# A change to a kernel

A Trainium2 kernel in Tile. Each change is traced through the code before it is run; then its result is given, and at the end why.

## The inputs

From the reference program:

~~~python
kernel_name = 'mk_conv_preact_d2_conv_nhwc96_8543c6'
~~~

The reference program's inputs, by name, type and shape:

~~~text
x: float32 [16, 64, 64, 96]
L0_conv_W1: float32 [384, 96]
L0_conv_b1: float32 [384]
L0_conv_W2: float32 [96, 384]
L0_conv_b2: float32 [96]
L0_conv_coef: float32 [384, 3]
L1_conv_in_proj_w: float32 [384, 96]
L1_conv_conv_w: float32 [192, 1, 3, 3]
L1_conv_conv_b: float32 [192]
L1_conv_x_proj_weight: float32 [4, 38, 192]
L1_conv_dt_projs_weight: float32 [4, 192, 6]
L1_conv_dt_projs_bias: float32 [4, 192]
L1_conv_A_logs: float32 [768, 16]
L1_conv_Ds: float32 [768]
L1_conv_out_norm_w: float32 [192]
L1_conv_out_norm_b: float32 [192]
L1_conv_out_proj_w: float32 [96, 192]
~~~

## The kernel

This version passes the check below. Parts that the changes do not touch are left out, as marked.

~~~python
from contextlib import ExitStack
import numpy as np
import concourse.bass as bass
import concourse.tile as tile
from concourse import mybir
from concourse._compat import with_exitstack
F32 = mybir.dt.float32
AF = mybir.ActivationFunctionType
ALU = mybir.AluOpType
AX = mybir.AxisListType
PSUM = bass.MemoryType.PSUM
C = 96
HW = 64
L = HW * HW
UPS = 2 * HW
HB = 3
DI = 2 * C
NS = 16
ND = 4
RANK = 6
T = 1024
NT = L // T
NQ = 4
QT = T // NQ
TB = 512
GEPS = 1e-5
NEPS = 1e-5
BOTH = "natural_log_exp_and_others"
POS = 3 * 8 * 6 * NQ
SLICES = 476
PSLICES = 60
@with_exitstack
def tile_two_blocks(
    ctx: ExitStack, tc: tile.TileContext,
    x, w1, w1t, b1, w2t, b2, coef, inpt, convw, convb, xpt, dtw, alog, dsk, onw, onb, opt,
    up, down, fold, ident, gmask, pmat, bumps, out,
):
    nc = tc.nc
    B = x.shape[0]
    const = ctx.enter_context(tc.tile_pool(name="const", bufs=1))
    dram = ctx.enter_context(tc.tile_pool(name="dram", bufs=2, space=bass.MemoryType.DRAM))
    dimg = ctx.enter_context(tc.tile_pool(name="dimg", bufs=3, space=bass.MemoryType.DRAM))
    def load(src, name):
        t = const.tile(list(src.shape), F32, name=name)
        nc.sync.dma_start(out=t, in_=src)
        return t
    w1t_s = load(w1t, "w1t_s")
    b1_s = load(b1, "b1_s")
    up_s = load(up, "up_s")
    down_s = load(down, "down_s")
# ... lines 51 to 58 left out
    pmat_s = load(pmat, "pmat_s")
    zwt_s = const.tile([C, DI], F32, name="zwt_s")
    nc.sync.dma_start(out=zwt_s, in_=inpt[:, DI:2 * DI])
    one_s = const.tile([128, 1], F32, name="one_s")
    nc.gpsimd.memset(one_s, 1.0)
    eps_g = const.tile([128, 1], F32, name="eps_g")
    nc.gpsimd.memset(eps_g, GEPS)
    eps_n = const.tile([128, 1], F32, name="eps_n")
    nc.gpsimd.memset(eps_n, NEPS)
    mean_s = const.tile([128, C], F32, name="mean_s")
    nc.gpsimd.memset(mean_s, 1.0 / DI)
    w2c_s = const.tile([128, HB, C], F32, name="w2c_s")
    mt_s = const.tile([C, C], F32, name="mt_s")
    cb_s = const.tile([C, 1], F32, name="cb_s")
    wtap_s = const.tile([C, 9, DI], F32, name="wtap_s")
    pd_s = const.tile([128, 2, DI], F32, name="pd_s")
    ow_s = const.tile([128, 2, C], F32, name="ow_s")
    ob_s = const.tile([128, 2, C], F32, name="ob_s")
    with tc.tile_pool(name="setup", bufs=1) as sp, tc.tile_pool(name="setup_ps", bufs=1, space=PSUM) as spp:
        w1_r = sp.tile([128, HB, C], F32, name="w1_r")
        nc.sync.dma_start(out=w1_r, in_=w1)
        w2_r = sp.tile([128, HB, C], F32, name="w2_r")
        nc.sync.dma_start(out=w2_r, in_=w2t)
        cf = sp.tile([128, HB, 3], F32, name="cf")
        nc.sync.dma_start(out=cf, in_=coef)
        b2_r = sp.tile([C, 1], F32, name="b2_r")
        nc.sync.dma_start(out=b2_r, in_=b2)
        w2c1 = sp.tile([128, HB, C], F32, name="w2c1")
        cv = sp.tile([128, HB], F32, name="cv")
# ... lines 88 to 93 left out
        m_ps = spp.tile([C, C], F32, name="m_ps")
# ... lines 95 to 97 left out
        cb_ps = spp.tile([C, 1], F32, name="cb_ps")
# ... lines 99 to 101 left out
        inx = sp.tile([C, DI], F32, name="inx")
        nc.sync.dma_start(out=inx, in_=inpt[:, 0:DI])
        cw = sp.tile([C, 9, DI], F32, name="cw")
# ... lines 105 to 109 left out
        dsk_r = sp.tile([128, 2, ND], F32, name="dsk_r")
        nc.sync.dma_start(out=dsk_r, in_=dsk)
        dsum = sp.tile([128, 2], F32, name="dsum")
        nc.vector.tensor_reduce(dsum, dsk_r, AX.X, ALU.add)
        nc.vector.memset(dsum[0:64, 1:2], 1.0)
        on_r = sp.tile([128, 2, 2], F32, name="on_r")
        nc.sync.dma_start(out=on_r[:, :, 0], in_=onw)
        nc.sync.dma_start(out=on_r[:, :, 1], in_=onb)
        op_r = sp.tile([128, 2, C], F32, name="op_r")
# ... lines 119 to 123 left out
    b16 = ctx.enter_context(tc.tile_pool(name="b16", bufs=1))
    b18 = ctx.enter_context(tc.tile_pool(name="b18", bufs=1))
    b12 = ctx.enter_context(tc.tile_pool(name="b12", bufs=1))
    b2p = ctx.enter_context(tc.tile_pool(name="b2", bufs=11))
    small = ctx.enter_context(tc.tile_pool(name="small", bufs=1))
    lin = const.tile([C, C], F32, name="lin")
    banks = []
    def bank(shape, name):
        return banks[-1].tile(shape, F32, name=name, tag="bank")
    def piece(shape, name):
        return b2p.tile(shape, F32, name=name, tag="piece")
    def norm(xt):
        s = small.tile([C, 8], F32, name="gs")
# ... lines 137 to 145 left out
        junk8 = small.tile([C, 8], F32, name="junk8")
        nmean = small.tile([C, 1], F32, name="nmean")
        nc.scalar.activation(junk8, m_ps, AF.Identity, scale=-1.0, accum_out=nmean)
        s2 = small.tile([C, 8], F32, name="gs2")
# ... lines 150 to 160 left out
        var = small.tile([C, 1], F32, name="var")
        nc.scalar.activation(junk8, v_ps, AF.Identity, accum_out=var)
        rg = small.tile([C, 1], F32, name="rg")
        nc.scalar.activation(var, var, AF.Ln, bias=eps_g[0:C])
        nc.scalar.activation(rg, var, AF.Exp, scale=-0.5)
        nb = small.tile([C, 1], F32, name="nb")
        yield
        nc.vector.tensor_mul(nb, nmean, rg)
        yield
        return rg, nb
    def front(mi):
        x_c = x[mi].rearrange("h c w -> c h w")
        x_h = x[mi]
        made = image[mi] = {
            "xs": dimg.tile([3, 128, L], F32, name="xs_d"),
            "z": dimg.tile([DI, L], F32, name="z_d"),
            "x1": dimg.tile([C, L], F32, name="x1_d"),
        }
        xt = b16.tile([C, L], F32, name="xt", tag="b16")
        nc.scalar.dma_start(out=xt.rearrange("c (h w) -> c h w", w=HW), in_=x_c)
        for _ in range(4):
            yield
        rg, nb = yield from norm(xt)
        nc.scalar.activation(lin, mt_s, AF.Identity, scale=rg)
        k_ps = bank([C, 1], "k_ps")
        nc.tensor.matmul(k_ps, lhsT=mt_s, rhs=nb, start=True, stop=True)
        yield
        shift = small.tile([C, 1], F32, name="shift")
        nc.vector.tensor_add(shift, k_ps, cb_s)
        nc.vector.tensor_add(lin, lin, ident_s[0:C, 0:C])
        yield
        s_d = dram.tile([UPS, C, HW], F32, name="s_d")
        def fetch_x(cg):
            xr = []
            for i in range(2):
                t = piece([128, 8, HW], "xr")
                for a in range(2):
                    c0 = 48 * a + 16 * cg + 8 * i
                    nc.sync.dma_start(out=t[64 * a:64 * a + 64], in_=x_h[:, c0:c0 + 8, :])
                xr.append(t)
            return xr
        for p0 in range(0, UPS, 32):
            t1 = b18.tile([HW, 32, C], F32, name="t1", tag="b18")
            t2 = b12.tile([UPS, 32, C], F32, name="t2", tag="b12")
            xr = fetch_x(0)
            for _ in range(3):
                yield
            for cg in range(3):
                u_ps = [bank([HW, 16, 32], "u_ps") for _ in range(2)]
                for k in range(16):
                    for a in range(2):
                        on = slice(64 * a, 64 * a + 64)
                        nc.tensor.matmul(
                            u_ps[a][:, k, :], lhsT=xr[k // 8][on, k % 8, :], rhs=up_s[on, p0:p0 + 32],
                            start=True, stop=True,
                        )
                    if k == 7:
                        yield
                if cg < 2:
                    xr = fetch_x(cg + 1)
                yield
                for a in range(2):
                    c0 = 48 * a + 16 * cg
                    nc.scalar.copy(t1[:, :, c0:c0 + 16].rearrange("w p c -> w c p"), u_ps[a])
                    yield
            def widen(g):
                ps = bank([C, 4, UPS], "xu_ps")
                for p in range(4):
                    nc.tensor.matmul(
                        ps[:, p, :], lhsT=t1[:, 4 * g + p, :], rhs=up_s[0:HW, :], start=True, stop=True
                    )
                return ps
            def normed(ps):
                xu = piece([C, 4, UPS], "xu")
                nc.scalar.activation(xu, ps, AF.Identity, scale=rg, bias=nb)
                return xu
            xu_ps = widen(0)
            yield
            xu = normed(xu_ps)
            yield
            o_last = None
            for g in range(8):
                h_ps, hsq = [None] * HB, [None] * HB
                for j in range(HB + 1):
                    if j:
                        hsq[j - 1] = piece([128, 4 * UPS], "hsq")
                        nc.scalar.activation(hsq[j - 1], h_ps[j - 1], AF.Square, bias=b1_s[:, j - 1:j])
                    elif o_last is not None:
                        nc.scalar.copy(*o_last)
                    if j < HB:
                        h_ps[j] = bank([128, 4 * UPS], "h_ps")
                        nc.tensor.matmul(
                            h_ps[j], lhsT=w1t_s[:, 128 * j:128 * (j + 1)],
                            rhs=xu.rearrange("c p q -> c (p q)"), start=True, stop=True,
                        )
                    elif g < 7:
                        xu_ps = widen(g + 1)
                    yield
                o_ps = bank([UPS, 4, C], "o_ps")
                for p in range(4):
                    if p == 2:
                        yield
                    for j in range(HB):
                        nc.tensor.matmul(
                            o_ps[:, p, :], lhsT=hsq[j][:, UPS * p:UPS * (p + 1)], rhs=w2c_s[:, j, :],
                            start=(j == 0), stop=(j == HB - 1),
                        )
                    if p == 1 and g < 7:
                        xu_next = normed(xu_ps)
                row = 4 * g
                o_last = t2[:, row:row + 4, :], o_ps
                if g < 7:
                    xu = xu_next
                yield
            nc.scalar.copy(*o_last)
            yield
            d_ps, sd = {}, {}
            for cg in range(3 + 2):
                if cg < 3:
                    d_ps[cg] = bank([128, 8, HW], "d_ps")
                    for k in range(8):
                        for e in range(4):
                            nc.tensor.matmul(
                                d_ps[cg][32 * e:32 * e + 32, k, :], lhsT=t2[:, :, 32 * cg + 8 * e + k], rhs=down_s,
                                start=True, stop=True,
                            )
                if cg - 2 in sd:
                    for e in range(4):
                        c0 = 32 * (cg - 2) + 8 * e
                        nc.sync.dma_start(out=s_d[p0:p0 + 32, c0:c0 + 8, :], in_=sd[cg - 2][32 * e:32 * e + 32])
                if cg - 1 in d_ps:
                    sd[cg - 1] = piece([128, 8, HW], "sd")
                    nc.scalar.copy(sd[cg - 1], d_ps.pop(cg - 1))
                yield
        s = [
            b12.tile([UPS, C, 32], F32, name="s0", tag="b12"), b18.tile([UPS, C, 32], F32, name="s1", tag="b18")
        ]
        for _ in range(2):
            yield
        for i in range(2):
            nc.scalar.dma_start(out=s[i], in_=s_d[:, :, 32 * i:32 * i + 32])
        for _ in range(8):
            yield
        x1 = xt
        x1v = x1.rearrange("c (h w) -> c w h", w=HW)
        done = None
        for j0 in range(0, HW + 8, 8):
            if done is not None:
                nc.scalar.activation(x1v[:, j0 - 8:j0, :], done, AF.Identity, bias=shift)
            if j0 < HW:
                done = bank([C, 8, HW], "e_ps")
                nc.tensor.matmul(
                    done, lhsT=lin, rhs=x1v[:, j0:j0 + 8, :], start=True, stop=False, skip_group_check=True
                )
                for j in range(8):
                    nc.tensor.matmul(
                        done[:, j, :], lhsT=s[j0 // 32][:, :, (j0 + j) % 32], rhs=down_s, start=False, stop=True,
                        skip_group_check=True,
                    )
            yield
        nc.scalar.dma_start(out=made["x1"], in_=x1)
        rg, nb = yield from norm(x1)
        xgp = b18.tile([C, HW + 2, HW + 2], F32, name="xgp", tag="b18")
        for edge in (xgp[:, 0, :], xgp[:, HW + 1, :], xgp[:, 1:HW + 1, 0], xgp[:, 1:HW + 1, HW + 1]):
            nc.vector.memset(edge, 0.0)
        for t in range(8):
            nc.scalar.activation(
                xgp[:, 8 * t + 1:8 * t + 9, 1:HW + 1],
                x1[:, TB * t:TB * t + TB].rearrange("c (h w) -> c h w", w=HW), AF.Identity, scale=rg, bias=nb,
            )
            yield
        for i, n, tiles, both in ((0, 128, 8, 0), (1, 64, 4, 4)):
            col = b16.tile([128, tiles * TB], F32, name="col", tag="b16")
            parts = [(n * k, t0) for k, t0 in enumerate((0, both)[:128 // n])]
            turned = None
            def turn(t, row, z):
                nc.scalar.copy(
                    col.rearrange("c (w h) -> c h w", w=HW)[:, 8 * t:8 * t + 8, :],
                    row.rearrange("c (h w) -> c h w", w=HW),
                )
                for p, t0 in parts:
                    cols = slice(TB * (t + t0), TB * (t + t0) + TB)
                    nc.sync.dma_start(out=made["xs"][2 * i, 0:n, cols], in_=row[p:p + n])
                    nc.sync.dma_start(out=made["z"][128 * i:128 * i + n, cols], in_=z[p:p + n])
            for t in range(tiles):
                c_ps = bank([128, 8, HW], "c_ps")
                for tap in range(9):
                    dy, dx = divmod(tap, 3)
                    for p, t0 in parts:
                        h0 = 8 * (t + t0) + dy
                        nc.tensor.matmul(
                            c_ps[p:p + n], lhsT=wtap_s[:, tap, 128 * i:128 * i + n],
                            rhs=xgp[:, h0:h0 + 8, dx:dx + HW], start=(tap == 0), stop=(tap == 8),
                            skip_group_check=True,
                        )
                    if tap == 2 and turned is not None:
                        turn(*turned)
                    if tap % 3 == 2 and tap < 8:
                        yield
                z_ps = bank([128, 8, HW], "z_ps")
                for p, t0 in parts:
                    h0 = 8 * (t + t0) + 1
                    nc.tensor.matmul(
                        z_ps[p:p + n], lhsT=zwt_s[:, 128 * i:128 * i + n], rhs=xgp[:, h0:h0 + 8, 1:HW + 1],
                        start=True, stop=True, skip_group_check=True,
                    )
                yield
                row, z = piece([128, TB], "row"), piece([128, TB], "z")
                nc.scalar.activation(row, c_ps.rearrange("c h w -> c (h w)"), AF.Silu, bias=convb_s[:, i:i + 1])
                nc.scalar.activation(z, z_ps.rearrange("c h w -> c (h w)"), AF.Silu)
                nc.scalar.preload_act_table_set(BOTH)
                turned = t, row, z
                yield
            turn(*turned)
            yield
            if i == 0:
                nc.scalar.dma_start(out=made["xs"][1], in_=col)
            else:
                for p, t0 in parts:
                    to = made["xs"][2, 64:128, :].rearrange("c (w h) -> c w h", h=HW)
                    nc.scalar.dma_start(
                        out=to[:, :, 8 * t0:8 * t0 + 32], in_=col[p:p + n].rearrange("c (w h) -> c w h", w=HW)
                    )
    def finish(mi):
        y_d, xs_d, z_d, x1_d = (image[mi][k] for k in ("y", "xs", "z", "x1"))
        ycol = [b18.tile([128, L], F32, name="ycol0", tag="b18"), b16.tile([64, L], F32, name="ycol1", tag="b16")]
        nc.scalar.dma_start(out=ycol[0], in_=y_d[1, 0:128, :])
        nc.scalar.dma_start(out=ycol[1], in_=y_d[1, 128:DI, :])
        def fetch_y(t):
            cols = slice(TB * t, TB * t + TB)
            y0, u0, yu = piece([128, TB], "y0"), piece([128, TB], "u0"), piece([128, TB], "yu")
            nc.sync.dma_start(out=y0, in_=y_d[0, 0:128, cols])
            nc.sync.dma_start(out=u0, in_=xs_d[0, :, cols])
            nc.sync.dma_start(out=yu[0:64], in_=y_d[0, 128:DI, cols])
            nc.sync.dma_start(out=yu[64:128], in_=xs_d[2, 0:64, cols])
            return y0, u0, yu
        ahead = fetch_y(0)
        for _ in range(6):
            yield
        tail = None
        for t in range(8):
            cols = slice(TB * t, TB * t + TB)
            y0, u0, yu = ahead
            yc, sq, yz = [], [], []
            for ob, n in ((0, 128), (1, 64)):
                oc = slice(128 * ob, 128 * ob + n)
                y_ps = bank([n, 8, HW], "yc")
                for i, (w, of) in enumerate(((pmat_s[:, 0, oc], y0), (pd_s[:, 0, oc], u0), (pd_s[:, 1, oc], yu))):
                    nc.tensor.matmul(
                        y_ps, lhsT=w, rhs=of.rearrange("c (h w) -> c h w", w=HW), start=(i == 0), stop=False
                    )
                if tail is not None:
                    tail = next(tail, None) and tail
                if ob == 1:
                    sq.append(piece([128, TB], "sq"))
                    nc.scalar.activation(sq[0], yc[0], AF.Square)
                yield
                for i in range(2):
                    nc.tensor.matmul(
                        y_ps, lhsT=pmat_s[0:128 if i == 0 else 64, i, oc],
                        rhs=ycol[i].rearrange("c (w h) -> c h w", h=HW)[:, 8 * t:8 * t + 8, :],
                        start=False, stop=(i == 1),
                    )
                if tail is not None:
                    tail = next(tail, None) and tail
                if ob == 0:
                    z0, z1, xt = piece([128, TB], "z0"), piece([64, TB], "z1"), piece([C, TB], "xt")
                    nc.sync.dma_start(out=z0, in_=z_d[0:128, cols])
                    nc.sync.dma_start(out=z1, in_=z_d[128:DI, cols])
                    nc.sync.dma_start(out=xt, in_=x1_d[:, cols])
                else:
                    yz.append(piece([128, TB], "yz"))
                    nc.vector.tensor_mul(yz[0], yc[0], z0)
                yc.append(y_ps.rearrange("c h w -> c (h w)"))
                yield
            v_ps = bank([C, TB], "v_ps")
            sq.append(piece([64, TB], "sq"))
            nc.scalar.activation(sq[1], yc[1], AF.Square)
            nc.tensor.matmul(v_ps, lhsT=mean_s, rhs=sq[0], start=True, stop=False)
            yield
            yz.append(piece([64, TB], "yz"))
            nc.vector.tensor_mul(yz[1], yc[1], z1)
            nc.tensor.matmul(v_ps, lhsT=mean_s[0:64], rhs=sq[1], start=False, stop=True)
            if t < 7:
                ahead = fetch_y(t + 1)
            yield
            r = piece([C, TB], "r")
            nc.scalar.activation(r, v_ps, AF.Ln, bias=eps_n[0:C])
            nc.scalar.activation(r, r, AF.Exp, scale=-0.5)
            o_ps = bank([C, TB], "o_ps")
            for i, n in ((0, 128), (1, 64)):
                nc.tensor.matmul(o_ps, lhsT=ow_s[0:n, i, :], rhs=yz[i], start=(i == 0), stop=(i == 1))
            yield
            e_ps = bank([C, TB], "oe_ps")
            for i, (w, of) in enumerate(((ob_s[:, 0, :], z0), (ob_s[0:64, 1, :], z1), (ident_s[0:C, 0:C], xt))):
                nc.tensor.matmul(e_ps, lhsT=w, rhs=of, start=(i == 0), stop=False)
            nc.vector.tensor_mul(r, o_ps, r)
            yield
            def end(r, e_ps, cols):
                nc.tensor.matmul(e_ps, lhsT=ident_s[0:C, 0:C], rhs=r, start=False, stop=True)
                yield True
                o = piece([C, TB], "o")
                nc.scalar.copy(o, e_ps)
                yield True
                nc.sync.dma_start(out=out[mi, :, cols], in_=o)
            tail = end(r, e_ps, cols)
        for _ in tail:
            yield
# ... lines 469 to 472 left out
    def scan():
        with ExitStack() as es:
            pj = es.enter_context(tc.tile_pool(name="sc_pj", bufs=1))
            up_ = es.enter_context(tc.tile_pool(name="sc_u", bufs=3))
            cp = es.enter_context(tc.tile_pool(name="sc_bc", bufs=5))
            p3 = es.enter_context(tc.tile_pool(name="sc_3", bufs=3))
            p4 = es.enter_context(tc.tile_pool(name="sc_4", bufs=4))
            p2 = es.enter_context(tc.tile_pool(name="sc_2", bufs=2))
            yp = es.enter_context(tc.tile_pool(name="sc_y", bufs=1))
            stp = es.enter_context(tc.tile_pool(name="sc_st", bufs=2))
            banks.append(es.enter_context(tc.tile_pool(name="b_ps", bufs=2, space=PSUM)))
            aps = es.enter_context(tc.tile_pool(name="sc_aps", bufs=2, space=PSUM))
            yps = es.enter_context(tc.tile_pool(name="sc_yps", bufs=1, space=PSUM))
            gps = es.enter_context(tc.tile_pool(name="sc_gps", bufs=1, space=PSUM))
            def project(mi, pair, lc, out):
                out["rows"] = rows = dram.tile([2, 2 * NS, T], F32, name="rows")
                out["delta"] = [dram.tile([128, T], F32, name=f"delta_d{v}") for v in range(3)]
                out["dtu"] = [dram.tile([128, T], F32, name=f"dtu_d{v}") for v in range(3)]
                xs_d = image[mi]["xs"]
                for t in range(0, T, TB):
                    u = []
                    for v in range(3):
                        uv = up_.tile([128, TB], F32, name="u")
# ... lines 496 to 499 left out
                    pp = gps.tile([128, TB], F32, name="pp", tag="g")
# ... lines 501 to 503 left out
                    pr = pj.tile([128, TB], F32, name="pr")
                    nc.scalar.activation(pr, pp, AF.Identity, bias=bumps_s)
                    for i, v in enumerate((0, 2, 1)):
                        if i == 0:
                            yield
                        s = gps.tile([128, TB], F32, name="s", tag="g")
# ... lines 510 to 516 left out
                        e = pj.tile([128, TB], F32, name="e")
                        d = pj.tile([128, TB], F32, name="d")
# ... lines 519 to 530 left out
                        dtu = pj.tile([128, TB], F32, name="dtu")
                        delta = pj.tile([128, TB], F32, name="delta")
# ... lines 533 to 538 left out
            def fetch(what, ctx, bi, e):
                v, s0, r = blocks[bi]
                t = (p4 if what == "dtu" else p3).tile([128, T], F32, name=what)
                nc.sync.dma_start(
                    out=t,
                    in_=ctx[what][v][32 * (s0 + e):32 * (s0 + e) + 32, :].unsqueeze(1).to_broadcast([32, NQ, T]),
                )
                return t
            def fetch_bc(ctx, r, j):
                got = []
                for what in range(2):
                    t = cp.tile([128, T], F32, name="bt" if what == 0 else "ct")
                    first = NS * what + NQ * j
                    nc.sync.dma_start(
                        out=t, in_=ctx["rows"][r, first:first + NQ, :].unsqueeze(0).to_broadcast([32, NQ, T])
                    )
                    got.append(t)
                return got
            ypart = {}
            def fetch_y0(lc, bi):
                y0 = yp.tile([128, 2 * QT], F32, name="y0")
                nc.sync.dma_start(out=y0, in_=ypart[lc, bi])
                return y0
# ... lines 562 to 570 left out
            def group(n, e):
                st, bi, _ = units[n]
                v, s0, r = blocks[bi]
                return 2 * steps[st][1] + r, s0 + e if v < 2 else 4 + e
            das, bs, hcs = {}, {}, {}
            def decay(n, e):
                k, g = group(n, e)
                da = aps.tile([128, T], F32, name="da")
                nc.scalar.activation(da, ops["delta", n // NQ, e], AF.Exp, scale=a_s[:, k, g, units[n][2]:units[n][2] + 1])
                das[n, e] = da
            def drive(n, e):
                b = p3.tile([128, T], F32, name="b")
                nc.gpsimd.tensor_mul(b, ops["dtu", n // NQ, e], bc[blocks[units[n][1]][2], units[n][2]][0])
                bs[n, e] = b
            def recur(n, e, out):
                st, bi, j = units[n]
                pair = steps[st][1]
                da, b = das.pop((n, e)), bs.pop((n, e))
                before = 0.0 if st % NT == 0 else states[bi][0][:, e, j:j + 1]
                if pair == 0:
                    nc.vector.tensor_tensor_scan(out, da, b, before, ALU.mult, ALU.add)
                else:
                    nc.vector.tensor_tensor_scan(out[:, ::-1], da[:, ::-1], b[:, ::-1], before, ALU.mult, ALU.add)
            def keep(n, e, h, copy):
                st, bi, j = units[n]
                if st % NT < NT - 1:
                    end = h[:, T - 1:T] if steps[st][1] == 0 else h[:, 0:1]
                    copy(states[bi][1][:, e, j:j + 1], end)
            def read_out(n):
                st, bi, j = units[n]
                _, pair, lc = steps[st]
                if j == 0:
                    ys[n // NQ] = yps.tile([128, 2, QT], F32, name="y")
# ... lines 604 to 616 left out
            def store(n):
                st, bi, _ = units[n]
                mi, pair, lc = steps[st]
                v, s0, r = blocks[bi]
                yt = yp.tile([128, 2, QT], F32, name="yt")
                nc.scalar.copy(yt, ys.pop(n // NQ))
                yield
                if pair == 0:
                    part = dram.tile([128, 2 * QT], F32, name="part", tag=f"part{lc}_{bi}")
                    ypart[lc, bi] = part
                    nc.sync.dma_start(out=part, in_=yt.rearrange("p e t -> p (e t)"))
                else:
                    g = s0 if v < 2 else 4
                    for q in range(NQ):
                        first = T * lc + QT * q
# ... lines 632 to 637 left out
            class Background:
                def __init__(self, gen, slices, positions):
                    self.gen, self.slices, self.positions, self.at, self.n = gen, slices, positions, 0, 0
                def slot(self):
                    self.at += 1
                    if self.gen is not None and self.n * self.positions < self.at * self.slices:
                        self.n += 1
                        if next(self.gen, 0) == 0:
                            self.gen = None
                def drain(self):
                    while self.gen is not None:
                        self.n += 1
                        if next(self.gen, 0) == 0:
                            self.gen = None
            nothing = Background(None, 0, 1)
            ahead_gen = behind_gen = step_gen = nothing
            def slot():
                step_gen.slot()
                (ahead_gen if ahead_gen.gen is not None else behind_gen).slot()
            for e in range(2):
                drive(0, e)
                decay(0, e)
            last = len(units) - 1
            storing = None
            for n, (st, bi, j) in enumerate(units):
                mi, pair, lc = steps[st]
                v, s0, r = blocks[bi]
                m = n // NQ
                if n % per_image == 0:
                    image[mi]["y"] = dram.tile([2, DI, L], F32, name="y_d")
                    behind_gen.drain()
                    ahead_gen = behind_gen = nothing
                    if mi + 1 < B:
                        ahead_gen = Background(front(mi + 1), SLICES, POS)
                elif n % per_image == 2 and mi > 0:
                    behind_gen = Background(finish(mi - 1), SLICES, POS)
                if j == 0:
                    if bi == 0 and st + 1 < len(steps):
                        if steps[st + 1][0] > mi:
                            ahead_gen.drain()
                        step_gen = Background(project(*steps[st + 1], ctxs[st + 1]), PSLICES, 62)
                    new = stp.tile([128, 2, NQ], F32, name="new", tag=f"st{bi}")
# ... lines 680 to 700 left out
                hc = p2.tile([128, T], F32, name="hc")
# ... lines 702 to 711 left out
                h = p2.tile([128, T], F32, name="h")
                recur(n, 1, h)
                keep(n, 1, h, nc.vector.tensor_copy)
                if n < last:
                    decay(n + 1, 1)
                if n and units[n - 1][2] == NQ - 1:
                    storing = store(n - 1)
                    next(storing)
                nc.gpsimd.tensor_mul(h, h, bc[r, j][1])
                hcs[n, 1] = h
                slot()
                if storing is not None:
                    next(storing, 0)
                    storing = None
                if bi == 2:
                    bc[1, j] = fetch_bc(ctxs[st], 1, j)
                elif bi == len(blocks) - 1 and st + 1 < len(steps):
                    bc[0, j] = fetch_bc(ctxs[st + 1], 0, j)
            read_out(last)
            for _ in store(last):
                pass
            behind_gen.drain()
            banks.pop()
    with tc.manual_schedule():
        with tc.tile_pool(name="first_ps", bufs=8, space=PSUM) as pool:
            banks.append(pool)
            for _ in front(0):
                pass
            banks.pop()
        scan()
        with tc.tile_pool(name="last_ps", bufs=8, space=PSUM) as pool:
            banks.append(pool)
            for _ in finish(B - 1):
                pass
            banks.pop()
def _low_pass(n, edge):
    r = np.zeros(n)
    lo = n // 4
    r[:lo] = 1.0
    r[n - lo + 1:] = 1.0
    r[lo] = r[n - lo] = edge
    k = np.arange(n)
    return (np.cos(2 * np.pi * (np.outer(k, k) % n) / n) @ r) / n
def _constants():
    p, j = np.arange(UPS)[:, None], np.arange(HW)[None, :]
    up = 2.0 * _low_pass(UPS, 1.0)[(p - 2 * j) % UPS]
    down = _low_pass(UPS, 0.5)[(2 * j - p) % UPS]
    c = np.arange(C)
    p128, c32 = np.arange(128), np.arange(32)
    bumps = np.zeros((128, 1))
    bumps[[2 * NS + RANK, 64 + 2 * NS + RANK]] = 1.0
    made = {
        "up": np.concatenate([up.T, up.T]),
        "down": down,
        "fold": p128[:, None] // NQ == c32[None, :],
        "ident": np.eye(128),
        "gmask": (c[:, None] // 3 == c[None, :] // 3) / (3.0 * L),
        "pmat": _blocks(np.eye(DI) - 1.0 / DI),
        "bumps": bumps,
    }
    return {k: np.ascontiguousarray(v, dtype=np.float32) for k, v in made.items()}
def _blocks(a):
    return np.stack([a[0:128], np.concatenate([a[128:], a[128:]])], axis=1)
def _layout(i):
    xpt = np.zeros((128, 2, 3, 128), np.float32)
    dtw = np.zeros((128, 2, 3, 128), np.float32)
    xw = i["L1_conv_x_proj_weight"]
    for k in range(ND):
        p, o = k // 2, 64 * (k % 2)
        rows = np.concatenate([xw[k, RANK:], xw[k, :RANK]]).T
        xpt[:, p, k % 2, o:o + 2 * NS + RANK] = rows[0:128]
        xpt[o:o + 64, p, 2, o:o + 2 * NS + RANK] = rows[128:]
        steps = np.concatenate([i["L1_conv_dt_projs_weight"][k].T, i["L1_conv_dt_projs_bias"][k][None, :]])
        at = slice(o + 2 * NS, o + 2 * NS + RANK + 1)
        dtw[at, p, k % 2, :] = steps[:, 0:128]
        dtw[at, p, 2, o:o + 64] = steps[:, 128:]
    alog = i["L1_conv_A_logs"].reshape(ND, DI // 32, 32, NQ, NQ).transpose(2, 4, 0, 1, 3)
    w1, w2 = i["L0_conv_W1"], i["L0_conv_W2"]
# ... lines 790 to 810 left out
def kernel(**inputs):
# ... lines 812 to 814 left out
    B = arrays["x"].shape[0]
    nc = bacc.Bacc("TRN2", target_bir_lowering=False, num_devices=1)
    args = {
        k: nc.dram_tensor(f"in_{k}", a.shape, mybir.dt.from_np(a.dtype), kind="ExternalInput").ap()
        for k, a in arrays.items()
    }
    args["out"] = nc.dram_tensor("out_0", (B, C, L), F32, kind="ExternalOutput").ap()
# ... lines 822 to 827 left out
~~~

## The check

Each version is built for the chip and then run in the instruction-level simulator with its race detector on. The run must end, and the outputs must be finite and agree with the reference within bounds. A version can fail by a data race, a semaphore race, a deadlock, NaN or inf, wrong values, a read of memory that it has not written, or a refusal by the build. The simulator fills memory that was never written with NaN and refuses most reads of bytes that still belong to an earlier tile. Tile gives a tile its slot at its first write; tiles of one tag take their slots in the order in which the code first writes them, while other ready work may be reordered; a deadlock over slots is found when the kernel is built. The race detector takes semaphore waits and drains, with what follows from them, as order. Queue order serves between TensorE's matmuls and transposes, except in the row-tile case below; on another engine it does not order a compute instruction's write after an earlier compute instruction's read, whatever the distance. It also counts as data races, when nothing orders them, two engines on one PSUM bank and 32-partition quadrant, reads included; two matmuls from different row tiles of one tiling mode into one bank and quadrant; and two Pool instructions in which different Q7 cores both read or both write the same 16 partitions, the cores being counted from each operand's start partition. A wait on an engine's compute instruction covers its earlier compute instructions. Most reads of SBUF or PSUM bytes last written under another tensor's name are refused, padding included.

## Change 1, to the kernel above

~~~diff
--- before.py
+++ after.py
@@ -12,7 +12,9 @@
 C = 96
 HW = 64
 L = HW * HW
-UPS = 2 * HW
+UPS = 100
+PP = 25
+PG = 5
 HB = 3
 DI = 2 * C
 NS = 16
@@ -189,7 +191,7 @@
         nc.vector.tensor_add(shift, k_ps, cb_s)
         nc.vector.tensor_add(lin, lin, ident_s[0:C, 0:C])
         yield
-        s_d = dram.tile([UPS, C, HW], F32, name="s_d")
+        s_d = dram.tile([UPS, HW, C], F32, name="s_d")
         def fetch_x(cg):
             xr = []
             for i in range(2):
@@ -199,19 +201,49 @@
                     nc.sync.dma_start(out=t[64 * a:64 * a + 64], in_=x_h[:, c0:c0 + 8, :])
                 xr.append(t)
             return xr
-        for p0 in range(0, UPS, 32):
-            t1 = b18.tile([HW, 32, C], F32, name="t1", tag="b18")
-            t2 = b12.tile([UPS, 32, C], F32, name="t2", tag="b12")
+        def widen(t1, g):
+            ps = bank([C, PG, UPS], "xu_ps")
+            for p in range(PG):
+                nc.tensor.matmul(
+                    ps[:, p, :], lhsT=t1[:, PG * g + p, :], rhs=up_s[0:HW, :], start=True, stop=True
+                )
+            return ps
+        def normed(ps):
+            xu = piece([C, PG, UPS], "xu")
+            nc.scalar.activation(xu, ps, AF.Identity, scale=rg, bias=nb)
+            return xu
+        t2 = []
+        def narrow():
+            d_ps = bank([128, PG * C], "d_ps")
+            for a in range(2):
+                nc.tensor.matmul(
+                    d_ps[64 * a:64 * a + 64], lhsT=down_s, rhs=t2[a].rearrange("q p c -> q (p c)"),
+                    start=True, stop=True, skip_group_check=True,
+                )
+            t2.clear()
+            return d_ps
+        def stow(sd, row):
+            for a in range(2):
+                nc.sync.dma_start(
+                    out=s_d[row + PG * a:row + PG * a + PG].rearrange("p j c -> j p c"),
+                    in_=sd[64 * a:64 * a + 64].rearrange("j (p c) -> j p c", c=C),
+                )
+        def keep_o(o_ps):
+            t2.append(piece([UPS, PG, C], "t2"))
+            nc.scalar.copy(t2[-1], o_ps)
+        o_last = None
+        for p0 in range(0, UPS, PP):
+            t1 = b18.tile([HW, PP, C], F32, name="t1", tag="b18")
             xr = fetch_x(0)
             for _ in range(3):
                 yield
             for cg in range(3):
-                u_ps = [bank([HW, 16, 32], "u_ps") for _ in range(2)]
+                u_ps = [bank([HW, 16, PP], "u_ps") for _ in range(2)]
                 for k in range(16):
                     for a in range(2):
                         on = slice(64 * a, 64 * a + 64)
                         nc.tensor.matmul(
-                            u_ps[a][:, k, :], lhsT=xr[k // 8][on, k % 8, :], rhs=up_s[on, p0:p0 + 32],
+                            u_ps[a][:, k, :], lhsT=xr[k // 8][on, k % 8, :], rhs=up_s[on, p0:p0 + PP],
                             start=True, stop=True,
                         )
                     if k == 7:
@@ -221,43 +253,43 @@
                 yield
                 for a in range(2):
                     c0 = 48 * a + 16 * cg
-                    nc.scalar.copy(t1[:, :, c0:c0 + 16].rearrange("w p c -> w c p"), u_ps[a])
+                    nc.scalar.copy(t1[:, :, c0:c0 + 16], u_ps[a].rearrange("w c p -> w p c"))
                     yield
-            def widen(g):
-                ps = bank([C, 4, UPS], "xu_ps")
-                for p in range(4):
-                    nc.tensor.matmul(
-                        ps[:, p, :], lhsT=t1[:, 4 * g + p, :], rhs=up_s[0:HW, :], start=True, stop=True
-                    )
-                return ps
-            def normed(ps):
-                xu = piece([C, 4, UPS], "xu")
-                nc.scalar.activation(xu, ps, AF.Identity, scale=rg, bias=nb)
-                return xu
-            xu_ps = widen(0)
+            xu_ps = widen(t1, 0)
             yield
             xu = normed(xu_ps)
             yield
-            o_last = None
-            for g in range(8):
+            for g in range(PP // PG):
+                row = p0 + PG * g
                 h_ps, hsq = [None] * HB, [None] * HB
+                sd = None
+                def square(j):
+                    hsq[j] = piece([128, PG * UPS], "hsq")
+                    nc.scalar.activation(hsq[j], h_ps[j], AF.Square, bias=b1_s[:, j:j + 1])
                 for j in range(HB + 1):
-                    if j:
-                        hsq[j - 1] = piece([128, 4 * UPS], "hsq")
-                        nc.scalar.activation(hsq[j - 1], h_ps[j - 1], AF.Square, bias=b1_s[:, j - 1:j])
-                    elif o_last is not None:
-                        nc.scalar.copy(*o_last)
+                    if j == 0 and o_last is not None:
+                        keep_o(o_last)
+                    elif j == 1 and len(t2) == 2:
+                        square(0)
+                        d_ps = narrow()
+                        yield
+                        sd = piece([128, PG * C], "sd")
+                        nc.scalar.copy(sd, d_ps)
+                    elif j:
+                        square(j - 1)
+                    if j == 2 and sd is not None:
+                        stow(sd, row - 2 * PG)
                     if j < HB:
-                        h_ps[j] = bank([128, 4 * UPS], "h_ps")
+                        h_ps[j] = bank([128, PG * UPS], "h_ps")
                         nc.tensor.matmul(
                             h_ps[j], lhsT=w1t_s[:, 128 * j:128 * (j + 1)],
                             rhs=xu.rearrange("c p q -> c (p q)"), start=True, stop=True,
                         )
-                    elif g < 7:
-                        xu_ps = widen(g + 1)
+                    elif g < PP // PG - 1:
+                        xu_ps = widen(t1, g + 1)
                     yield
-                o_ps = bank([UPS, 4, C], "o_ps")
-                for p in range(4):
+                o_ps = bank([UPS, PG, C], "o_ps")
+                for p in range(PG):
                     if p == 2:
                         yield
                     for j in range(HB):
@@ -265,56 +297,58 @@
                             o_ps[:, p, :], lhsT=hsq[j][:, UPS * p:UPS * (p + 1)], rhs=w2c_s[:, j, :],
                             start=(j == 0), stop=(j == HB - 1),
                         )
-                    if p == 1 and g < 7:
+                    if p == 1 and g < PP // PG - 1:
                         xu_next = normed(xu_ps)
-                row = 4 * g
-                o_last = t2[:, row:row + 4, :], o_ps
-                if g < 7:
+                o_last = o_ps
+                if g < PP // PG - 1:
                     xu = xu_next
                 yield
-            nc.scalar.copy(*o_last)
-            yield
-            d_ps, sd = {}, {}
-            for cg in range(3 + 2):
-                if cg < 3:
-                    d_ps[cg] = bank([128, 8, HW], "d_ps")
-                    for k in range(8):
-                        for e in range(4):
-                            nc.tensor.matmul(
-                                d_ps[cg][32 * e:32 * e + 32, k, :], lhsT=t2[:, :, 32 * cg + 8 * e + k], rhs=down_s,
-                                start=True, stop=True,
-                            )
-                if cg - 2 in sd:
-                    for e in range(4):
-                        c0 = 32 * (cg - 2) + 8 * e
-                        nc.sync.dma_start(out=s_d[p0:p0 + 32, c0:c0 + 8, :], in_=sd[cg - 2][32 * e:32 * e + 32])
-                if cg - 1 in d_ps:
-                    sd[cg - 1] = piece([128, 8, HW], "sd")
-                    nc.scalar.copy(sd[cg - 1], d_ps.pop(cg - 1))
-                yield
+            if p0 + PP < UPS:
+                keep_o(o_last)
+                o_last = None
+                yield
+                if len(t2) == 2:
+                    d_ps = narrow()
+                    yield
+                    sd = piece([128, PG * C], "sd")
+                    nc.scalar.copy(sd, d_ps)
+                    yield
+                    stow(sd, row - PG)
+        keep_o(o_last)
+        yield
+        d_ps = narrow()
+        yield
+        sd = piece([128, PG * C], "sd")
+        nc.scalar.copy(sd, d_ps)
+        yield
+        stow(sd, UPS - 2 * PG)
+        JS = 44
         s = [
-            b12.tile([UPS, C, 32], F32, name="s0", tag="b12"), b18.tile([UPS, C, 32], F32, name="s1", tag="b18")
+            b18.tile([UPS, JS, C], F32, name="s0", tag="b18"), b12.tile([UPS, HW - JS, C], F32, name="s1", tag="b12")
         ]
         for _ in range(2):
             yield
-        for i in range(2):
-            nc.scalar.dma_start(out=s[i], in_=s_d[:, :, 32 * i:32 * i + 32])
+        for i, on in enumerate((slice(0, JS), slice(JS, HW))):
+            nc.scalar.dma_start(out=s[i], in_=s_d[:, on, :])
         for _ in range(8):
             yield
         x1 = xt
-        x1v = x1.rearrange("c (h w) -> c w h", w=HW)
+        x1v = x1.rearrange("c (h w) -> c h w", w=HW)
         done = None
         for j0 in range(0, HW + 8, 8):
             if done is not None:
-                nc.scalar.activation(x1v[:, j0 - 8:j0, :], done, AF.Identity, bias=shift)
+                nc.scalar.activation(
+                    x1v[:, :, j0 - 8:j0], done.rearrange("c w h -> c h w"), AF.Identity, bias=shift
+                )
             if j0 < HW:
                 done = bank([C, 8, HW], "e_ps")
                 nc.tensor.matmul(
-                    done, lhsT=lin, rhs=x1v[:, j0:j0 + 8, :], start=True, stop=False, skip_group_check=True
+                    done.rearrange("c w h -> c h w"), lhsT=lin, rhs=x1v[:, :, j0:j0 + 8], start=True, stop=False,
+                    skip_group_check=True,
                 )
                 for j in range(8):
                     nc.tensor.matmul(
-                        done[:, j, :], lhsT=s[j0 // 32][:, :, (j0 + j) % 32], rhs=down_s, start=False, stop=True,
+                        done[:, j, :], lhsT=s[(j0 + j) // JS][:, (j0 + j) % JS, :], rhs=down_s, start=False, stop=True,
                         skip_group_check=True,
                     )
             yield
@@ -335,8 +369,8 @@
             turned = None
             def turn(t, row, z):
                 nc.scalar.copy(
-                    col.rearrange("c (w h) -> c h w", w=HW)[:, 8 * t:8 * t + 8, :],
-                    row.rearrange("c (h w) -> c h w", w=HW),
+                    col.rearrange("c (w h) -> c w h", w=HW)[:, :, 8 * t:8 * t + 8],
+                    row.rearrange("c (h w) -> c w h", w=HW),
                 )
                 for p, t0 in parts:
                     cols = slice(TB * (t + t0), TB * (t + t0) + TB)
@@ -378,9 +412,12 @@
             else:
                 for p, t0 in parts:
                     to = made["xs"][2, 64:128, :].rearrange("c (w h) -> c w h", h=HW)
-                    nc.scalar.dma_start(
-                        out=to[:, :, 8 * t0:8 * t0 + 32], in_=col[p:p + n].rearrange("c (w h) -> c w h", w=HW)
-                    )
+                    for w0 in range(0, HW, 16):
+                        nc.sync.dma_start(
+                            out=to[:, w0:w0 + 16, 8 * t0:8 * t0 + 32],
+                            in_=col[p:p + n].rearrange("c (w h) -> c w h", w=HW)[:, w0:w0 + 16, :],
+                        )
+                        yield
     def finish(mi):
         y_d, xs_d, z_d, x1_d = (image[mi][k] for k in ("y", "xs", "z", "x1"))
         ycol = [b18.tile([128, L], F32, name="ycol0", tag="b18"), b16.tile([64, L], F32, name="ycol1", tag="b16")]
@@ -401,6 +438,10 @@
         for t in range(8):
             cols = slice(TB * t, TB * t + TB)
             y0, u0, yu = ahead
+            z0, z1, xt = piece([128, TB], "z0"), piece([64, TB], "z1"), piece([C, TB], "xt")
+            nc.sync.dma_start(out=z0, in_=z_d[0:128, cols])
+            nc.sync.dma_start(out=z1, in_=z_d[128:DI, cols])
+            nc.sync.dma_start(out=xt, in_=x1_d[:, cols])
             yc, sq, yz = [], [], []
             for ob, n in ((0, 128), (1, 64)):
                 oc = slice(128 * ob, 128 * ob + n)
@@ -417,18 +458,13 @@
                 yield
                 for i in range(2):
                     nc.tensor.matmul(
-                        y_ps, lhsT=pmat_s[0:128 if i == 0 else 64, i, oc],
-                        rhs=ycol[i].rearrange("c (w h) -> c h w", h=HW)[:, 8 * t:8 * t + 8, :],
+                        y_ps.rearrange("c h w -> c w h"), lhsT=pmat_s[0:128 if i == 0 else 64, i, oc],
+                        rhs=ycol[i].rearrange("c (w h) -> c w h", h=HW)[:, :, 8 * t:8 * t + 8],
                         start=False, stop=(i == 1),
                     )
                 if tail is not None:
                     tail = next(tail, None) and tail
-                if ob == 0:
-                    z0, z1, xt = piece([128, TB], "z0"), piece([64, TB], "z1"), piece([C, TB], "xt")
-                    nc.sync.dma_start(out=z0, in_=z_d[0:128, cols])
-                    nc.sync.dma_start(out=z1, in_=z_d[128:DI, cols])
-                    nc.sync.dma_start(out=xt, in_=x1_d[:, cols])
-                else:
+                if ob == 1:
                     yz.append(piece([128, TB], "yz"))
                     nc.vector.tensor_mul(yz[0], yc[0], z0)
                 yc.append(y_ps.rearrange("c h w -> c (h w)"))
@@ -444,7 +480,7 @@
             if t < 7:
                 ahead = fetch_y(t + 1)
             yield
-            r = piece([C, TB], "r")
+            r = sq[0][0:C]
             nc.scalar.activation(r, v_ps, AF.Ln, bias=eps_n[0:C])
             nc.scalar.activation(r, r, AF.Exp, scale=-0.5)
             o_ps = bank([C, TB], "o_ps")
@@ -643,9 +679,10 @@
                     if self.gen is not None and self.n * self.positions < self.at * self.slices:
                         self.n += 1
                         if next(self.gen, 0) == 0:
-                            self.gen = None
+                            self.gen = None; print('end',self.n,self.at,self.slices)
                 def drain(self):
                     while self.gen is not None:
+                        print('draining',self.n)
                         self.n += 1
                         if next(self.gen, 0) == 0:
                             self.gen = None
@@ -744,18 +781,15 @@
             for _ in finish(B - 1):
                 pass
             banks.pop()
-def _low_pass(n, edge):
-    r = np.zeros(n)
-    lo = n // 4
-    r[:lo] = 1.0
-    r[n - lo + 1:] = 1.0
-    r[lo] = r[n - lo] = edge
-    k = np.arange(n)
-    return (np.cos(2 * np.pi * (np.outer(k, k) % n) / n) @ r) / n
+def _rows(edge):
+    p, j = np.arange(UPS)[:, None], np.arange(HW)[None, :]
+    k = np.arange(1, HW // 2 + 1)
+    weight = np.where(k == HW // 2, edge, 1.0)
+    at = (p * HW - j * UPS) % (UPS * HW)
+    return 1.0 + 2.0 * np.cos(2 * np.pi * ((at[:, :, None] * k) % (UPS * HW)) / (UPS * HW)) @ weight
 def _constants():
-    p, j = np.arange(UPS)[:, None], np.arange(HW)[None, :]
-    up = 2.0 * _low_pass(UPS, 1.0)[(p - 2 * j) % UPS]
-    down = _low_pass(UPS, 0.5)[(2 * j - p) % UPS]
+    up = _rows(1.0) / HW
+    down = _rows(0.5) / UPS
     c = np.arange(C)
     p128, c32 = np.arange(128), np.arange(32)
     bumps = np.zeros((128, 1))
~~~

### Trace

1. Hunks, in order.
- `UPS` 128→100, `PP=25`, `PG=5`; `s_d` becomes `[100,64,96]`.
- `widen` and `normed` move above the loop; new helpers `narrow`, `stow`, `keep_o`; `t2` moves from `b12` to tag `piece`; `u_ps` is `[64,16,25]`.
- The `t1` copy's rearrange moves to the PSUM side; the group loop has 5 trips, with `narrow` at `j == 1`.
- `s` splits at `JS=44` over `b18` and `b12`; `done` is written through a transposed view.
- `turn` changes views; the `xs[2,64:128]` store becomes 4 sync DMAs per part.
- `finish`: the `z0,z1,xt` loads move up; `y_ps` gets a transposed view; `r` aliases `sq[0]`.
- Two prints; `_rows` replaces `_low_pass`.

Partly left out: `_layout`, `kernel`, `norm`, `project`, `read_out`, `store`; nothing below rests on them.

2. Do the constants still give the same operator? Old `up` is (1/64)(1 + 2Σ w_k cos(2πk(p/128 − j/64))), k = 1..32. In the new code `at/(UPS*HW)` = p/100 − j/64, divided by `HW`: the same interpolant on 100 points. `down` divides by `UPS` with edge 0.5. The nonlinearity is `AF.Square`, so frequencies reach 64. On 100 points k in 51..64 aliases to 100 − k, that is 36..49, all above the 32 that `down` keeps. The kept band is therefore the same on both axes. `up_s` is `[128,100]`, `down_s` `[100,64]`; the last slice `p0:p0+PP` is 75:100.

3. Bank sizes, in fp32 columns against 512: `u_ps` 400, `xu_ps` 500, `h_ps` 500, `o_ps` 480, `d_ps` 480. Slices `u_ps[a][:, k, :]` start at 100k bytes; the Trainium skill, "SBUF — State Buffer", requires only a start at a multiple of the element size, here 4. SBUF: pieces are at most 2048 B; `s0` is 16896 B, below `xgp`'s 17424 B; `b12` falls to 7680 B. No pool grows.

4. Does `stow` cover each row of `s_d` once, with the right pair? Group n covers rows 5n..5n+4.
- p0=0: g1 keeps o0; g2 (row 10) keeps o1, narrows, stows at 0; g4 (row 20) stows at 10; the tail keeps o4, `len(t2)` = 1.
- p0=25: g0 has `o_last` None; g1 (row 30) keeps o5, stows at 20 (o4, o5); g3 (row 40) stows at 30; g4 keeps o8; the tail keeps o9 and stows at `row - PG` = 40.
- p0=50 repeats the first pattern: 50, 60, with o14 held.
- p0=75: stows at 70 and 80; g4 keeps o18; after the loop o19 is kept and `UPS - 2*PG` = 90 is stowed.

Rows 0..99 are all written before `s[i]` is loaded.

5. `narrow`: `lhsT=down_s` has K=100 and M=64, with output at partition 0 or 64, giving `[j,(p c)]`. Both matmuls start at row 0 and write different quadrants, so the row-tile rule is not touched. `stow` keeps j in dim 0 on the SBUF side, and `row + PG*a` matches `t2[a]`. In the last stage `s[(j0+j)//44][:, (j0+j)%44, :]` gives `s0` index 43 for column 43, `s1` index 0 for 44 and index 19 for 63, inside 20.

6. Can two banks (`b_ps`, bufs=2) deadlock? On a narrowing trip `xu_ps` was already read by `normed` at `p == 1`, so `h_ps[0]` takes its bank. `keep_o` frees `o_ps` for `d_ps`. `square(0)` stands before `narrow()` and frees a bank for `h_ps[1]`. The `sd` copy frees one for `h_ps[2]`, `square(1)` one for `widen`, and `square(2)` one for `o_ps`. At a pass boundary `keep_o(o_last)` precedes the two `u_ps` tiles. Every release is written ahead of the write that needs it.

7. Pieces in `front` (11 slots). One `t2` is held across the boundaries at rows 25 and 75. While it is held, at most 4 `xr` are live (5 in all); later `xu`, `xu_next` and 3 `hsq` (6 in all). On a narrowing trip `xu`, `hsq[0]`, two `t2` and `sd` make 5, and 8 bounds the whole trip. Eleven other pieces are first written during the hold, but the `xr` tiles are released after their matmuls, so a free slot exists for `xu_next`. `s0` takes `b18` after `t1`'s last `widen`; `xgp` takes it after the last `done` matmul.

8. `done`: the output view `[C,64,8]` matches `x1v[:, :, j0:j0+8]` and addresses all 512 columns. The Trainium skill, "PSUM — Partial Sum Buffer", states that a strided output sets the written-bits on the columns it addresses, and that a non-contiguous pattern slows the matmul. All bits are thus set by the `start=True` matmul, and each `done[:, j, :]` accumulates at (w=j, h). The evacuation uses the same view into columns `j0-8:j0`, which the matmul of the previous trip has read; that activation waits on `done`, which follows the read.

9. `turn`: the destination is `[128,64,8]` at h = 8t..8t+7, the source is `row` as `c w h`; the element mapping is unchanged. For i=1, h has 32 entries and t=3 ends at 32. The split DMAs cover w 0..63 for `t0` 0 and 4, so h 0..63. `project` for the next image is created after `ahead_gen.drain()`, so its reads are traced after these writes. Yields per pass fall from 71 to about 51, and 8 are added here; `finish` still starts only once `ahead_gen.gen` is None.

10. `y_ps`: the first three matmuls fill 512 columns, and the last two add through `[n,64,8]`, matching `ycol[i][:, :, 8t:8t+8]`. Element (h,w) receives `ycol[w, 8t+h]` as before. These carry no `skip_group_check`; the group covers the same bytes of one tile, and how the check treats a changed view is not printed.

11. `r = sq[0][0:C]`: is the `Ln` write ordered after TensorE's read of `sq[0]`? That read is the `start=True` matmul into `v_ps`. `Ln` waits on the `stop=True` matmul of `v_ps`, a later TensorE instruction, and that wait covers the earlier one. All 96 partitions are written under `sq`'s name before `Exp`, `tensor_mul` and the `end` matmul read them.

12. Pieces in `finish`. At the top of trip t the live tiles are `y0,u0,yu` and `r`; the old `z0,z1,xt` were last read by the `e_ps` matmuls written earlier. Three loads make 7. At `fetch_y(t+1)` the live set is `z0,z1,xt`, two `sq`, two `yz`, `o` at worst, and three new tiles: 11. The store of `o` is issued at `ob == 1`, ahead of those loads. The prints run in Python and emit no instruction.

13. Weighing: values, indices, slots and banks all close. The riskiest new access is the `Ln` write into `sq[0][0:C]`, closed by its wait on `nc.tensor.matmul(v_ps, lhsT=mean_s[0:64], rhs=sq[1], start=False, stop=True)`. Residual doubt lies first in how the check treats the transposed `y_ps` view, then in slot handling for the held `t2`; no printed line shows either failing. The version should pass.

Verdict before the run: it passes the check (chance of passing: 72 in 100).

### Result

The version passed the check.

## Why change 1 passed

A near version read memory that it had not written, or went out of bounds:

~~~text
RuntimeError: Attempt to read data for psum tensor d_ps_567 (id: 37) accessed memory that's potentially conflicting with
  - h_ps_505 (line 134, id: 29)
~~~

From that version to this one (the hunks that bear on the fault; 4 others are left out):

~~~diff
--- before.py
+++ after.py
@@ -202,7 +202,37 @@
                 xr.append(t)
             return xr
+        def widen(t1, g):
+            ps = bank([C, PG, UPS], "xu_ps")
+            for p in range(PG):
+                nc.tensor.matmul(
+                    ps[:, p, :], lhsT=t1[:, PG * g + p, :], rhs=up_s[0:HW, :], start=True, stop=True
+                )
+            return ps
+        def normed(ps):
+            xu = piece([C, PG, UPS], "xu")
+            nc.scalar.activation(xu, ps, AF.Identity, scale=rg, bias=nb)
+            return xu
+        t2 = []
+        def narrow():
+            d_ps = bank([128, PG * C], "d_ps")
+            for a in range(2):
+                nc.tensor.matmul(
+                    d_ps[64 * a:64 * a + 64], lhsT=down_s, rhs=t2[a].rearrange("q p c -> q (p c)"),
+                    start=True, stop=True, skip_group_check=True,
+                )
+            t2.clear()
+            return d_ps
+        def stow(sd, row):
+            for a in range(2):
+                nc.sync.dma_start(
+                    out=s_d[row + PG * a:row + PG * a + PG].rearrange("p j c -> j p c"),
+                    in_=sd[64 * a:64 * a + 64].rearrange("j (p c) -> j p c", c=C),
+                )
+        def keep_o(o_ps):
+            t2.append(piece([UPS, PG, C], "t2"))
+            nc.scalar.copy(t2[-1], o_ps)
+        o_last = None
         for p0 in range(0, UPS, PP):
             t1 = b18.tile([HW, PP, C], F32, name="t1", tag="b18")
-            t2 = b12.tile([UPS, PP, C], F32, name="t2", tag="b12")
             xr = fetch_x(0)
             for _ in range(3):
@@ -270,39 +300,35 @@
                     if p == 1 and g < PP // PG - 1:
                         xu_next = normed(xu_ps)
-                row = PG * g
-                o_last = t2[:, row:row + PG, :], o_ps
+                o_last = o_ps
                 if g < PP // PG - 1:
                     xu = xu_next
                 yield
-            nc.scalar.copy(*o_last)
-            yield
-            d_ps, sd = {}, {}
-            for cg in range(3 + 2):
-                if cg < 3:
-                    d_ps[cg] = bank([128, 8, HW], "d_ps")
-                    for k in range(8):
-                        for e in range(4):
-                            nc.tensor.matmul(
-                                d_ps[cg][32 * e:32 * e + PP, k, :], lhsT=t2[:, :, 32 * cg + 8 * e + k], rhs=down_s,
-                                start=True, stop=True,
-                            )
-                if cg - 2 in sd:
-                    for e in range(4):
-                        c0 = 32 * (cg - 2) + 8 * e
-                        nc.sync.dma_start(
-                            out=s_d[:, p0:p0 + PP, c0:c0 + 8, :].rearrange("i p c j -> p i (c j)"),
-                            in_=sd[cg - 2][32 * e:32 * e + PP].rearrange("p i c j -> p i (c j)"),
-                        )
-                if cg - 1 in d_ps:
-                    sd[cg - 1] = piece([128, 2, 8, 32], "sd")
-                    nc.scalar.copy(sd[cg - 1].rearrange("p i c j -> p c i j"), d_ps.pop(cg - 1).rearrange("p c (i j) -> p c i j", i=2))
-                yield
+            if p0 + PP < UPS:
+                keep_o(o_last)
+                o_last = None
+                yield
+                if len(t2) == 2:
+                    d_ps = narrow()
+                    yield
+                    sd = piece([128, PG * C], "sd")
+                    nc.scalar.copy(sd, d_ps)
+                    yield
+                    stow(sd, row - PG)
+        keep_o(o_last)
+        yield
+        d_ps = narrow()
+        yield
+        sd = piece([128, PG * C], "sd")
+        nc.scalar.copy(sd, d_ps)
+        yield
+        stow(sd, UPS - 2 * PG)
+        JS = 44
         s = [
-            b12.tile([UPS, C, 32], F32, name="s0", tag="b12"), b18.tile([UPS, C, 32], F32, name="s1", tag="b18")
+            b18.tile([UPS, JS, C], F32, name="s0", tag="b18"), b12.tile([UPS, HW - JS, C], F32, name="s1", tag="b12")
         ]
         for _ in range(2):
             yield
-        for i in range(2):
-            nc.scalar.dma_start(out=s[i], in_=s_d[i])
+        for i, on in enumerate((slice(0, JS), slice(JS, HW))):
+            nc.scalar.dma_start(out=s[i], in_=s_d[:, on, :])
         for _ in range(8):
             yield
~~~

The rule comes from the check and the message: for most reads of SBUF or PSUM, every byte that an instruction reads from a tile must have been last written under that tile's name. With `PP = 25` the weakest place is the evacuation of `d_ps`, which reads all 128 partitions.

The near version wrote `d_ps[cg][32 * e:32 * e + PP, k, :]`, that is partitions 0..24, 32..56, 64..88 and 96..120, and then copied the whole of `d_ps.pop(cg - 1)`. Partitions 25..31, 57..63, 89..95 and 121..127, 28 in all, still held an earlier tile's bytes. The message names a read of `d_ps_567` in conflict with `h_ps_505`; both tiles come from the tag `"bank"`. It names no instruction; that copy is the one printed reader of `d_ps` there. The original kernel was protected by `32 * e:32 * e + 32`, four times 32 partitions.

In this version `narrow` writes `d_ps[64 * a:64 * a + 64]` for a = 0 and 1. `down_s` is `[100,64]`, so each matmul fills 64 partitions over all `PG * C` = 480 columns, and `nc.scalar.copy(sd, d_ps)` reads 128 × 480 written elements. The near version's stores took `32 * e:32 * e + PP` alone, so the stale partitions would likely not have reached `s_d` (not run).

On a chip. No chip run of this version is shown, and a pass in the simulator leaves that open.

The trace in hindsight. The forecast was right. Step 5 decided it: M=64 at partitions 0 and 64 covers `d_ps`, though the step did not tie that to the copy into `sd`.

Step 6: "`xu_ps` was already read by `normed` at `p == 1`, so `h_ps[0]` takes its bank" stands: no narrowing trip is at g0, and `normed` ran in the trip before each one.

Step 7: "Eleven other pieces are first written during the hold" undercounts: 6 `xr`, `xu`, 3 `hsq`, `xu_next`, then the next `t2` and the `hsq` of `square(0)` make 13 before `narrow` reads the held tile.

Step 10 rested on unprinted behaviour of the check. The pass settles that doubt and the held `t2` slot, for the build and simulator.

To carry over. When a block size stops being a multiple of 32 and matmul outputs are packed into one PSUM tile at partition offsets, list the partitions the matmuls write and compare them with the partitions the evacuating copy reads.
